# A change to a kernel

A Trainium2 kernel in raw Bass. Each change is traced through the code before it is run; then its result is given, and at the end why.

## The inputs

From the reference program:

~~~python
kernel_name = 'mk_seq_preln_d1_jaxref_r8_5138e8'
_drawn_inputs = setup_inputs
def setup_inputs(seed: int=0):
    np.random.seed(seed)
    _w = jnp.asarray
    def _L0_attn_setup():
        import jax, jax.numpy as jnp
        import numpy as np
        D_MODEL = 128
        NUM_HEADS = 16
        D_H = D_MODEL // NUM_HEADS
        BATCH, SEQ = (4, 256)
        key = jax.random.key(seed)
        kx, kq, kk, kv, ko = jax.random.split(key, 5)
        sigma = (2.0 / (D_MODEL + D_MODEL)) ** 0.5
        def trunc(k):
            return jax.random.truncated_normal(k, -3.0, 3.0, (D_MODEL, D_MODEL), dtype=jnp.float32) * sigma
        return {'x': jax.random.normal(kx, (BATCH, SEQ, D_MODEL), dtype=jnp.float32), 'Wq': trunc(kq), 'Wk': trunc(kk), 'Wv': trunc(kv), 'Wo': trunc(ko)}
    _L0_attn_in = _L0_attn_setup()
    def _L0_ffn_setup():
        import jax, jax.numpy as jnp
        import numpy as np
        BLOCK = 16
        _GRID = jnp.array([0.0, 0.5, 1.0, 1.5, 2.0, 3.0, 4.0, 6.0], dtype=jnp.float32)
        _MID = jnp.array([0.25, 0.75, 1.25, 1.75, 2.5, 3.5, 5.0], dtype=jnp.float32)
        def fp4_quant_dequant(x):
            shape = x.shape
            xb = x.reshape(shape[:-1] + (shape[-1] // BLOCK, BLOCK))
            scale = jnp.max(jnp.abs(xb), axis=-1, keepdims=True) / 6.0
            scale = jnp.maximum(scale, jnp.float32(1e-12))
            xn = xb / scale
            idx = jnp.searchsorted(_MID, jnp.abs(xn))
            q = _GRID[idx] * jnp.sign(xn) * scale
            return q.reshape(shape)
        def fp4_linear(x, w):
            xq = fp4_quant_dequant(x)
            wq = fp4_quant_dequant(w)
            return jnp.einsum('bsk,nk->bsn', xq, wq)
        key = jax.random.key(seed)
        k1, k2, k3, k4 = jax.random.split(key, 4)
        H, I = (128, 352)
        x = jax.random.normal(k1, (4, 512, H), dtype=jnp.float32)
        w_gate = jax.random.normal(k2, (I, H), dtype=jnp.float32) * 0.02
        w_up = jax.random.normal(k3, (I, H), dtype=jnp.float32) * 0.02
        w_down = jax.random.normal(k4, (H, I), dtype=jnp.float32) * 0.02
        return {'x': x, 'w_gate': w_gate, 'w_up': w_up, 'w_down': w_down}
    _L0_ffn_in = _L0_ffn_setup()
    _d = {'L0_attn_x': _L0_attn_in['x'], 'L0_attn_Wq': _L0_attn_in['Wq'], 'L0_attn_Wk': _L0_attn_in['Wk'], 'L0_attn_Wv': _L0_attn_in['Wv'], 'L0_attn_Wo': _L0_attn_in['Wo'], 'L0_ffn_w_gate': _L0_ffn_in['w_gate'], 'L0_ffn_w_up': _L0_ffn_in['w_up'], 'L0_ffn_w_down': _L0_ffn_in['w_down']}
    _x0 = _d['L0_attn_x']
    _d['L0_attn_x'] = jax.random.normal(jax.random.fold_in(jax.random.key(seed), 1), (8, 512, 128), dtype=_x0.dtype)
    del _x0
    return _d
def setup_inputs(seed=0):
    import zlib
    import numpy as np
    out = dict(_drawn_inputs(seed))
    spreads = {}
    factors = {'L0_ffn_w_gate': 5.744, 'L0_ffn_w_up': 5.587, 'L0_ffn_w_down': 5.616}
    for name, (base, spread) in spreads.items():
        noise = np.random.default_rng([zlib.crc32(name.encode()), seed]).standard_normal(out[name].shape)
        drawn = base * np.exp(spread * noise) if base else spread * noise
        out[name] = jnp.asarray(drawn.astype(out[name].dtype))
    for name, factor in factors.items():
        out[name] = (out[name] * factor).astype(out[name].dtype)
    return out
~~~

## The kernel

This version passes the check below. Parts that the changes do not touch are left out, as marked.

~~~python
from contextlib import ExitStack
import concourse.bass as bass
from concourse import mybir
ALU = mybir.AluOpType
ACT = mybir.ActivationFunctionType
AX = mybir.AxisListType.X
F32 = mybir.dt.float32
BF16 = mybir.dt.bfloat16
I32 = mybir.dt.int32
P = 128
B = 8
S = 512
D = 128
H = 16
DH = D // H
NT = S // P
G = 4
NG = H // G
# ... lines 19 to 25 left out
SU = 11
TU = 5
F = 352
BLK = 16
FT = 3
FR = F - (FT - 1) * P
MAGIC = 1.5 * 2.0 ** 22
NUDGE = 1.0 + 2.0 ** -22
TINY = 1e-12
# ... lines 35 to 46 stand in the diff
            continue
        if step in ("S", "split") and not ahead:
# ... lines 49 to 55 stand in the diff
        if step in ("LN1", "LN2") and g != 0:
# ... lines 57 to 65 stand in the diff
SHARED_FIRST = shared_list(True, False)
SHARED_MID = shared_list(False, False)
SHARED_LAST = shared_list(False, True)
def shared_no(b, g, step):
    if isinstance(b, int) and b == 0:
        return SHARED_BEFORE + SHARED_FIRST.index((g, step)) + 1
# ... lines 72 to 78 stand in the diff
    if u < 4:
        return 3, u, 1
# ... lines 81 to 97 left out
def layer(nc, x, w_attn, w_gate, w_up, w_down, out, scratch):
    ctx = ExitStack()
    with ctx:
        def sb(name, shape, dt=F32):
            return ctx.enter_context(nc.sbuf_tensor(name, shape, dt))
        def pb(name, shape, dt=F32):
            return ctx.enter_context(nc.psum_tensor(name, shape, dt))
        def sem(name):
            return ctx.enter_context(nc.semaphore(name))
        xs = sb("xs", [P, B * NT, D])
        wa = sb("wa", [P, 4, D])
        ident = sb("ident", [P, P])
# ... lines 110 to 116 left out
        xn = sb("xn", [P, NT, D])
# ... lines 118 to 122 left out
        shift = sb("shift", [P, NT, 2, G], BF16)
        shrow = sb("shrow", [2 * G, S], BF16)
        vaug = sb("vaug", [P, NT, H, 32])
        pt = sb("pt", [P, 2, 10, S])
        ots = sb("ots", [P, S])
        rden = sb("rden", [P, NT, G])
# ... lines 129 to 134 stand in the diff
        xq = sb("xq", [P, NT * D])
# ... lines 136 to 141 stand in the diff
        inv = sb("inv", [P, NT * F // BLK])
        amaxx = sb("amaxx", [P, NT * D // BLK])
        sclx = sb("sclx", [P, NT * D // BLK])
        invx = sb("invx", [P, NT * D // BLK])
        ptf = pt[:, :, :, :].rearrange("p a k n -> p (a k n)")
        NH = NT * F
        hv, hc, ht = ptf[:, 0:NH], ptf[:, NH:2 * NH], ptf[:, 2 * NH:3 * NH]
        xv, xc, xt_ = ptf[:, 3 * NH:3 * NH + S], ptf[:, 3 * NH + S:3 * NH + 2 * S], ptf[:, 3 * NH + 2 * S:3 * NH + 3 * S]
        st = [pb(f"st{i}", [P, 2 * S]) for i in range(2)]
        sm = [pb(f"sm{i}", [P, S]) for i in range(2)]
        ot = pb("ot", [P, S])
        sh = pb("sh", [P, S])
        shb = sh[:, :].bitcast(BF16)
        x0_loaded, xr_loaded, w_loaded, fw_loaded = sem("x0_loaded"), sem("xr_loaded"), sem("w_loaded"), sem("fw_loaded")
        zeroed, stack_zeroed, consts = sem("zeroed"), sem("stack_zeroed"), sem("consts")
        ln_stats, ln_aggr, eps_added, rstd_ready = sem("ln_stats"), sem("ln_aggr"), sem("eps_added"), sem("rstd_ready")
        xn_ready = sem("xn_ready")
        shared_full, shared_drained = sem("shared_full"), sem("shared_drained")
        hi_ready, rest_ready, mid_ready, lo_ready = sem("hi_ready"), sem("rest_ready"), sem("mid_ready"), sem("lo_ready")
        hi_stored, mid_stored, lo_stored = sem("hi_stored"), sem("mid_stored"), sem("lo_stored")
        stack_loaded = [sem(f"stack_loaded{g}") for g in range(NG)]
        shift_loaded = [sem(f"shift_loaded{g}") for g in range(NG)]
        sm_full, sm_reduced = sem("sm_full"), sem("sm_reduced")
# ... lines 165 to 171 stand in the diff
        xv_dram = x.rearrange("b (t p) d -> p (b t) d", p=P)
        out_v = out.rearrange("b (t p) d -> p b t d", p=P)
        def rows(engine, body):
            body(0, True, False)
            with engine.Fori(1, B - 1) as b:
                body(b, False, False)
            body(B - 1, False, True)
        def wait_apart(engine, semaphore, value, passed):
# ... lines 180 to 185 stand in the diff
                    for side in range(2):
                        wait_apart(sp, ready, 2 * nb + 1 + side, passed_sync)
# ... lines 188 to 192 left out
            def load_stack(nb, g):
# ... lines 194 to 196 left out
                sp.dma_start(qk[0:NR, G * g:G * g + G, :, :].rearrange("r h q n -> r h (q n)"),
                             scratch[nb, G * g:G * g + G, :, :].rearrange("h r n -> r h n")).then_inc(stack_loaded[g], 16)
            def load_shift(b, g):
                wait_apart(sp, shared_drained, shared_no(b, g, "sh"), passed_sync)
                t = (g + 1) % NG
                sp.dma_start(qk[NZ:NS_ROWS, G * t:G * t + G, 0, :], shrow[:, :]).then_inc(shift_loaded[t], 16)
# ... lines 203 to 206 left out
            for t in range(FT):
                n = min(P, F - t * P)
                sp.dma_start(wraw[0:n, t * P:t * P + P], w_gate[t * P:t * P + n, :]).then_inc(fw_loaded, 16)
                sp.dma_start(wraw[0:n, (FT + t) * P:(FT + t) * P + P], w_up[t * P:t * P + n, :]).then_inc(fw_loaded, 16)
            sp.dma_start(wraw[:, 2 * FT * P:], w_down).then_inc(fw_loaded, 16)
# ... lines 212 to 215 left out
            sp.wait_ge(shared_drained, SHARED_BEFORE)
            sp.dma_start(qk[NZ:NS_ROWS, 0:G, 0, :], shrow[:, :]).then_inc(shift_loaded[0], 16)
            def body(b, first, last):
                for g in range(NG):
                    if g == 0:
                        if not first:
                            wait_apart(sp, st_full, b * (NG * TU), passed_sync)
                        load_stack(b, NG - 1)
                    elif not last:
                        wait_apart(sp, st_full, b * (NG * TU) + TU * g, passed_sync)
                        load_stack(b + 1, g - 1)
                    if not (last and g == NG - 1):
                        load_shift(b, g)
                    if g == 0 and not last:
                        store_parts(b + 1)
            rows(sp, body)
        def pool_attention(pool):
# ... lines 233 to 242 left out
            def rstd_of(n):
                wait_apart(pool, ln_aggr, n + 1, passed_pool)
                nc.gpsimd.tensor_scalar(veps[:, :], mv[:, :, 1], EPS, None, ALU.add).then_inc(eps_added, 1)
                wait_apart(pool, eps_added, n + 1, passed_pool)
                nc.gpsimd.tensor_tensor(rstd[:, :], veps[:, :], power[:, :], ALU.pow).then_inc(rstd_ready, 1)
            def split(nb, side):
# ... lines 249 to 272 left out
            def body(b, first, last):
                for g in range(NG):
                    for step, k in slot_order(g, first, last):
                        if step == "T" and k in (1, 3, 4):
                            wait_apart(pool, exp_done, b * (NG * TU) + (TU * g + k + 1), passed_pool)
                            for j in {1: (0,), 3: (1, 3), 4: (2,)}[k]:
                                keep_causal(g, j, b)
                        elif step == "LN1":
                            rstd_of(b + 1)
                        elif step == "Qp":
                            split(b + 1, 0)
                        elif step == "Kp":
                            split(b + 1, 1)
            rows(pool, body)
        def scalar_attention(act):
# ... lines 288 to 292 left out
            def drain(dst, src, no):
                act.wait_ge(shared_full, no)
                nc.scalar.activation(dst, src, ACT.Copy).then_inc(shared_drained, 1)
            drain(xnT[:, :], sh[:, :], 1)
            hi(0, 0, 2)
            hi(0, 1, 3)
            drain(shrow[:, :], shb[0:2 * G, 0:S], 4)
            def body(b, first, last):
                for g in range(NG):
                    for step, k in slot_order(g, first, last):
                        if step == "T":
                            if k == 0 and not (first and g < 2):
                                act.wait_ge(pv_done, b * NG + (g - 1))
                            act.wait_ge(st_full, b * (NG * TU) + (TU * g + k + 1))
                            nc.scalar.activation(pt[:, g % 2, 2 * k:2 * k + 2, :].rearrange("p k n -> p (k n)"),
                                                 st[(TU * g + k) % 2][:, :], ACT.Exp, scale=SCALE).then_inc(exp_done, 1)
                        elif step == "OE":
                            act.wait_ge(pv_done, b * NG + g)
                            nc.scalar.activation(ots[:, :], ot[:, :], ACT.Copy).then_inc(ot_drained, 1)
                        elif step == "sh":
                            act.wait_ge(shift_loaded[g], b * 16 + 16)
                            drain(shrow[:, :], shb[0:2 * G, 0:S], shared_no(b, g, "sh"))
                        elif step == "V":
                            if not first:
                                act.wait_ge(pv_done, b * NG)
                            else:
                                act.wait_ge(zeroed, 3)
                            drain(vaug[:, :, :, 0:DH], sh[:, :].rearrange("p (t h d) -> p t h d", t=NT, h=H),
                                  shared_no(b, g, "V"))
                        elif step == "xT":
                            drain(xnT[:, :], sh[:, :], shared_no(b, g, "xT"))
                        elif step == "Qp":
                            hi(b + 1, 0, shared_no(b, g, "Qp"))
                        elif step == "Kp":
# ... lines 327 to 332 stand in the diff
            drain(onT[:, :], sh[:, :], shared_no(B, 0, "A3T"))
        def vector_attention(dve):
# ... lines 335 to 342 left out
            def ln_b(nb):
                dve.wait_ge(rstd_ready, nb + 1)
                for t in range(NT):
                    last = nc.vector.tensor_scalar(xn[:, t, :], xs[:, NT * nb + t, :], mv[:, t, 0:1], rstd[:, t:t + 1],
                                                   ALU.subtract, ALU.mult)
                last.then_inc(xn_ready, 1)
            def remainder(nb, side):
                dve.wait_ge(hi_ready, 2 * nb + 1 + side)
                if not (isinstance(nb, int) and nb == 0):
                    dve.wait_ge(lo_ready, 2 * nb)
# ... lines 353 to 360 stand in the diff
                                        AX, ALU.max, negate=True).then_inc(sm_reduced, 1)
            def split_shift(slot):
                dve.wait_ge(sm_reduced, slot * SU + SU)
                nmv = nmax[:, :, :]
# ... lines 365 to 382 stand in the diff
            nc.vector.memset(qk[:, 0:H // 2, :, :].bitcast(I32), 0).then_inc(stack_zeroed, 1)
            dve.wait_ge(stack_zeroed, 2)
            nc.vector.memset(qk[NZ:NS_ROWS, :, 1, :], 1.0).then_inc(stack_zeroed, 1)
            remainder(0, 0)
# ... lines 387 to 393 stand in the diff
            def body(b, first, last):
# ... lines 395 to 401 stand in the diff
                        elif step == "LN1":
                            if first:
                                dve.wait_ge(xr_loaded, 16)
                            ln_a(b + 1)
                        elif step == "LN2":
                            ln_b(b + 1)
                        elif step == "Qp":
# ... lines 409 to 420 stand in the diff
                if not (isinstance(no, int) and no == 1):
                    pe.wait_ge(shared_drained, no - 1)
            def transpose_x(nb, no):
                pe.wait_ge(xn_ready, nb + 1)
                claim(no)
                for t in range(NT):
                    last = nc.tensor.transpose(sh[:, t * P:(t + 1) * P], xn[:, t, :], ident[:, :])
                last.then_inc(shared_full, 1)
            def project(side, no):
                claim(no)
                nc.tensor.matmul(sh[:, :], wa[:, side, :], xnT[:, :], start=True, stop=True).then_inc(shared_full, 1)
            def project_v(no):
# ... lines 433 to 436 left out
                last.then_inc(shared_full, 1)
            def max_unit(g, u, n0, parity, first_two):
                i, a0, k = s_unit(u)
                if not (first_two and u < 2):
                    pe.wait_ge(sm_reduced, n0 + (u - 1))
# ... lines 442 to 448 left out
            def exp_unit(g, u, b, first):
                if not (first and g == 0 and u < 2):
                    pe.wait_ge(exp_done, b * (NG * TU) + (TU * g + u - 1))
# ... lines 452 to 459 left out
            def weigh_v(g, j, b):
                pe.wait_ge(mask_done, b * (NG * NT) + (NT * g + MASK_NO[j]))
                for a in range(G):
                    bank, col = t_place(j, a)
                    w = S - P * j
                    last = nc.tensor.matmul(ot[32 * a:32 * a + 32, P * j:S], vaug[:, j, G * g + a, :],
                                            pt[:, g % 2, bank, col:col + w], start=(j == 0), stop=(j == PV_LAST),
# ... lines 467 to 479 stand in the diff
                last.then_inc(shared_full, 1)
            def project_o(no):
                claim(no)
# ... lines 483 to 488 stand in the diff
                claim(no)
                for t in range(NT):
                    last = nc.tensor.transpose(shb[0:2 * G, t * P:(t + 1) * P],
                                               shift[:, t, :, :].rearrange("p r a -> p (r a)"), identb[:, :])
                last.then_inc(shared_full, 1)
# ... lines 494 to 498 left out
            for s0 in range(2):
                pe.wait_ge(stack_loaded[s0], 16)
# ... lines 501 to 504 left out
            def body(b, first, last):
                for g in range(NG):
                    for step, k in slot_order(g, first, last):
# ... lines 508 to 511 left out
                        elif step == "sh":
                            transpose_shift(b * NG + (g + 1), shared_no(b, g, "sh"))
                        elif step == "S":
                            ga = (g + 2) % NG
                            if k == 0:
                                pe.wait_ge(stack_loaded[ga], b * 16 + (16 if g < 2 else 32))
# ... lines 518 to 531 stand in the diff
                            project(0, shared_no(b, g, "Qp"))
# ... lines 533 to 594 stand in the diff
                wait_apart(dve, f_stats, nb + 1, passed_vector)
# ... lines 596 to 639 stand in the diff
                wait_apart(pool, f_aggr, n + 1, passed_pool)
# ... lines 641 to 666 stand in the diff
                    act.wait_ge(gate_full, b * NT + (t + 1))
# ... lines 668 to 694 stand in the diff
                    pe.wait_ge(shared_drained, ATTENTION_USES)
                else:
                    pe.wait_ge(xqT_ready, nb)
# ... lines 698 to 706 stand in the diff
                        pe.wait_ge(h_done, b * NT + (t - 1))
                    o = S * (t % 2)
# ... lines 709 to 723 stand in the diff
                    pe.wait_ge(hqT_ready, b * NT + (t + 1))
                    if t == 0 and not first:
                        pe.wait_ge(y_done, b)
                    for f in range(FT):
                        n = min(P, F - f * P)
                        last = nc.tensor.matmul(ot[:, t * P:(t + 1) * P], hqT[0:n, t % 2, f * P:(f + 1) * P], wdT[0:n, f, :],
                                                start=(f == 0), stop=(f == FT - 1))
# ... lines 731 to 733 left out
                for t in range(NT):
# ... lines 735 to 741 stand in the diff
                sp.dma_start(out_v[:, b, :, :], xs[:, bass.ds(NT * b, NT), :]).then_inc(stored, 16)
            store(0)
            with sp.Fori(1, B) as b:
                store(b)
            sp.wait_ge(stored, 16 * B)
# ... lines 747 to 786 left out
~~~

## The check

Each version is built for the chip and then run in the instruction-level simulator with its race detector on. The run must end, and the outputs must be finite and agree with the reference within bounds. A version can fail by a data race, a semaphore race, a deadlock, NaN or inf, wrong values, a read of memory that it has not written, or a refusal by the build. The simulator fills memory that was never written with NaN and refuses most reads of bytes that still belong to an earlier tile.

## Change 1, to the kernel above

~~~diff
--- before.py
+++ after.py
@@ -35,12 +35,13 @@
 def slot_order(g, first, last):
     ahead = not (last and g >= NG - 2)
     behind = not (first and g == 0)
-    m = {0: ["V", "post", "xT", "Qp", "Kp"], 1: ["A3T", "post", "A3W", None, None],
-         2: [None, "post", None, None, None], 3: [None, "post", None, None, None]}[g]
-    order = [("T", 0), ("OE", 0), ("T", 1), ("sh", 0), ("S", 0), ("LN1", 0), ("S", 1), ("S", 2), ("T", 2),
-             (m[0], 0), ("S", 3), ("S", 4), ("LN2", 0), ("T", 3), ("PV", 0), (m[1], 0), ("S", 5), ("T", 4),
-             ("S", 6), ("S", 7), (m[2], 0), ("PV", 1), ("S", 8), ("PV", 3), (m[3], 0), ("S", 9), ("S", 10),
-             ("split", 0), (m[4], 0), ("PV", 2)]
+    m = {0: ["V", "xT", "Qp"], 1: ["A3T", "Kp", "A3W"], 2: [None, None, None], 3: [None, None, None]}[g]
+    if first and g == NG - 1:
+        m = ["Wg", "Wu", "Wd"]
+    order = [("OE", 0), ("T", 0), ("S", 0), ("T", 1), ("sh", 0), ("LN1", 0), ("S", 1), (m[0], 0), ("T", 2), ("S", 2),
+             ("turn", 0), ("S", 3), ("LN2", 0), ("T", 3), ("S", 4), (m[1], 0), ("WQ", 0), ("PV", 0), ("S", 5), ("T", 4),
+             ("S", 6), ("WQ", 1), ("PV", 1), ("S", 7), (m[2], 0), ("PV", 3), ("S", 8), ("WQ", 2), ("S", 9), ("PV", 2),
+             ("S", 10), ("split", 0)]
     out = []
     for step, k in order:
         if step is None:
@@ -49,7 +50,7 @@
             continue
         if step == "sh" and last and g == NG - 1:
             continue
-        if step in ("OE", "post") and not behind:
+        if step in ("OE", "turn") and not behind:
             continue
         if step in ("A3T", "A3W") and first:
             continue
@@ -57,9 +58,11 @@
             continue
         if step in ("LN1", "LN2", "xT", "Qp", "Kp") and last:
             continue
+        if step == "WQ" and not (first and g > 0):
+            continue
         out.append((step, k))
     return out
-SHARED = ("sh", "V", "post", "xT", "Qp", "Kp", "A3T", "A3W")
+SHARED = ("sh", "V", "xT", "Qp", "Kp", "A3T", "A3W", "Wg", "Wu", "Wd")
 def shared_list(first, last):
     return [(g, s) for g in range(NG) for s, _ in slot_order(g, first, last) if s in SHARED]
 SHARED_BEFORE = 4
@@ -72,7 +75,7 @@
     start = SHARED_BEFORE + len(SHARED_FIRST)
     if isinstance(b, int) and b >= B:
         done = start + (B - 2) * len(SHARED_MID) + len(SHARED_LAST)
-        return done + ["post", "A3T", "A3W"].index(step) + 1
+        return done + ["A3T", "A3W"].index(step) + 1
     steps = SHARED_LAST if isinstance(b, int) and b == B - 1 else SHARED_MID
     return (b - 1) * len(SHARED_MID) + (start + steps.index((g, step)) + 1)
 def s_unit(u):
@@ -129,6 +132,7 @@
         on = sb("on", [P, NT, D])
         onT = sb("onT", [P, S])
         wraw = sb("wraw", [P, 2 * FT * P + F])
+        wtmp = sb("wtmp", [P, 3, 2 * FT * P + F])
         wgT = sb("wgT", [P, F])
         wuT = sb("wuT", [P, F])
         wdT = sb("wdT", [P, FT, D])
@@ -136,6 +140,7 @@
         xqT = sb("xqT", [P, S])
         sg = sb("sg", [P, 2, F])
         hh = sb("hh", [P, NT * F])
+        hq = sb("hq", [P, NT * F])
         hqT = sb("hqT", [P, 2, FT * P])
         amax = sb("amax", [P, NT * F // BLK])
         scl = sb("scl", [P, NT * F // BLK])
@@ -165,7 +170,8 @@
         st_full, exp_done = sem("st_full"), sem("exp_done")
         shift_hi, shift_ready = sem("shift_hi"), sem("shift_ready")
         mask_done, pv_done, ot_drained = sem("mask_done"), sem("pv_done"), sem("ot_drained")
-        rden_ready = sem("rden_ready")
+        ot_turned, rden_ready, on_ready = sem("ot_turned"), sem("rden_ready"), sem("on_ready")
+        w_quant = sem("w_quant")
         y_ready = sem("y_ready")
         passed_vector, passed_pool, passed_sync = sem("passed_vector"), sem("passed_pool"), sem("passed_sync")
         block = ctx.enter_context(nc.Block())
@@ -180,6 +186,34 @@
             engine.wait_ge(semaphore, value)
             if not isinstance(value, int):
                 engine.sem_inc(passed, 1)
+        def bits(ap):
+            return ap.bitcast(I32)
+        def blocks(ap):
+            return ap.rearrange("p (k e) -> p k e", e=BLK)
+        def spread(ap, n):
+            return ap[:, 0:n // BLK].unsqueeze(2).to_broadcast([P, n // BLK, BLK])
+        def quantise_step(i, src, n, am, sc, iv, v, c, t, dst):
+            k = n // BLK
+            am, sc, iv = am[:, 0:k], sc[:, 0:k], iv[:, 0:k]
+            if i == 0:
+                return nc.vector.tensor_reduce(am, blocks(src), AX, ALU.max, apply_absolute_value=True)
+            if i == 1:
+                return nc.vector.tensor_scalar(sc, am, 1.0 / 6.0, TINY, ALU.mult, ALU.max)
+            if i == 2:
+                return nc.vector.tensor_scalar(am, sc, NUDGE, None, ALU.mult)
+            if i == 3:
+                return nc.vector.reciprocal(iv, am)
+            if i == 4:
+                return nc.vector.tensor_tensor(blocks(v), blocks(src), spread(iv, n), ALU.mult)
+            if i == 5:
+                return nc.vector.tensor_scalar(bits(c), bits(v), 0x7F800000, None, ALU.bitwise_and)
+            if i == 6:
+                return nc.vector.tensor_scalar(c, c, 1.0, MAGIC, ALU.max, ALU.mult)
+            if i == 7:
+                return nc.vector.tensor_tensor(t, v, c, ALU.add)
+            if i == 8:
+                return nc.vector.tensor_tensor(v, t, c, ALU.subtract)
+            return nc.vector.tensor_tensor(blocks(dst), blocks(v), spread(sc, n), ALU.mult)
         def sync_attention(sp):
             def store_parts(nb):
                 for part, ready, stored in ((0, hi_ready, hi_stored), (1, mid_ready, mid_stored), (2, lo_ready, lo_stored)):
@@ -327,6 +361,15 @@
                             hi(b + 1, 1, shared_no(b, g, "Kp"))
                         elif step == "A3T":
                             drain(onT[:, :], sh[:, :], shared_no(b, g, "A3T"))
+                        elif step == "Wg":
+                            drain(wgT[:, :], sh[:, 0:F], shared_no(b, g, step))
+                        elif step == "Wu":
+                            drain(wuT[:, :], sh[:, 0:F], shared_no(b, g, step))
+                        elif step == "Wd":
+                            act.wait_ge(shared_full, shared_no(b, g, step))
+                            nc.scalar.activation(wdT[:, 0:FT - 1, :].rearrange("p t d -> p (t d)"), sh[:, 0:(FT - 1) * P], ACT.Copy)
+                            nc.scalar.activation(wdT[0:FR, FT - 1, :], sh[0:FR, (FT - 1) * P:FT * P], ACT.Copy)\
+                                .then_inc(shared_drained, 1)
             rows(act, body)
             act.wait_ge(pv_done, B * NG)
             nc.scalar.activation(ots[:, :], ot[:, :], ACT.Copy).then_inc(ot_drained, 1)
@@ -353,8 +396,11 @@
                 nc.vector.tensor_tensor(rest[:, side, :], sh[:, :], parts[:, side, 0, :], ALU.subtract).then_inc(rest_ready, 1)
                 dve.wait_ge(rest_ready, 2 * nb + 1 + side)
                 dve.sem_inc(shared_drained, 1)
-            def reduce_unit(n0, u, parity):
+            def reduce_unit(slot, u, parity):
                 i, a, k = s_unit(u)
+                n0 = slot * SU
+                if u == 0 and not (isinstance(slot, int) and slot == 0):
+                    dve.wait_ge(shift_ready, slot)
                 dve.wait_ge(sm_full, n0 + (u + 1))
                 w = P * (i + 1)
                 nc.vector.tensor_reduce(nmax[:, i, a:a + k], sm[parity][:, 0:k * w].rearrange("p (k n) -> p k n", k=k),
@@ -365,18 +411,27 @@
                 nc.vector.tensor_copy(shift[:, :, 0, :], nmv).then_inc(shift_hi, 1)
                 dve.wait_ge(shift_hi, slot + 1)
                 nc.vector.tensor_tensor(shift[:, :, 1, :], nmv, shift[:, :, 0, :], ALU.subtract).then_inc(shift_ready, 1)
-            def normalise(g, slot, no):
-                ov = sh[:, :].rearrange("p (t a e) -> p t a e", t=NT, a=G)
-                dve.wait_ge(shared_full, no)
+            def normalise(g, slot):
+                ov = ot[:, :].rearrange("p (t a e) -> p t a e", t=NT, a=G)
+                dve.wait_ge(ot_turned, slot + 1)
                 nc.vector.reciprocal(rden[:, :, :], ov[:, :, :, DH]).then_inc(rden_ready, 1)
                 dve.wait_ge(rden_ready, slot + 1)
                 nc.vector.tensor_tensor(on[:, :, G * DH * g:G * DH * (g + 1)].rearrange("p t (a d) -> p t a d", a=G),
                                         ov[:, :, :, 0:DH], rden[:, :, :].unsqueeze(3).to_broadcast([P, NT, G, DH]),
-                                        ALU.mult).then_inc(shared_drained, 1)
+                                        ALU.mult).then_inc(on_ready, 1)
             def add_x(b, no):
                 dve.wait_ge(shared_full, no)
                 xb = xs[:, bass.ds(NT * b, NT), :]
                 nc.vector.tensor_tensor(xb, xb, sh[:, :].rearrange("p (t d) -> p t d", t=NT), ALU.add).then_inc(shared_drained, 1)
+            def quantise_weights(i):
+                NW = 2 * FT * P + F
+                if i == 0:
+                    dve.wait_ge(fw_loaded, 16 * (2 * FT + 1))
+                for n in (i,) if i < 8 else (8, 9):
+                    if n:
+                        dve.wait_ge(w_quant, n)
+                    quantise_step(n, wraw[:, :], NW, amax, scl, inv, wtmp[:, 0, :], wtmp[:, 1, :], wtmp[:, 2, :],
+                                  wraw[:, :]).then_inc(w_quant, 1)
             dve.wait_ge(x0_loaded, 16)
             ln_a(0)
             ln_b(0)
@@ -387,7 +442,7 @@
             remainder(0, 1)
             for s0 in range(2):
                 for u in range(SU):
-                    reduce_unit(s0 * SU, u, (s0 * SU + u) % 2)
+                    reduce_unit(s0, u, (s0 * SU + u) % 2)
                 if s0 == 1:
                     dve.wait_ge(shared_full, SHARED_BEFORE)
                 split_shift(s0)
@@ -395,7 +450,7 @@
                 for g in range(NG):
                     for step, k in slot_order(g, first, last):
                         if step == "S":
-                            reduce_unit(b * (NG * SU) + SU * (g + 2), k, (SU * g + k) % 2)
+                            reduce_unit(b * NG + (g + 2), k, (SU * g + k) % 2)
                         elif step == "split":
                             dve.wait_ge(shared_full, shared_no(b, g, "sh"))
                             split_shift(b * NG + (g + 2))
@@ -409,12 +464,16 @@
                             remainder(b + 1, 0)
                         elif step == "Kp":
                             remainder(b + 1, 1)
-                        elif step == "post":
-                            normalise((g - 1) % NG, b * NG + (g - 1), shared_no(b, g, "post"))
+                        elif step == "turn":
+                            if g == 1 and not first:
+                                dve.wait_ge(shared_full, shared_no(b, g, "A3T"))
+                            normalise((g - 1) % NG, b * NG + (g - 1))
+                        elif step == "WQ":
+                            quantise_weights(3 * (g - 1) + k)
                         elif step == "A3W":
                             add_x(b - 1, shared_no(b, g, "A3W"))
             rows(dve, body)
-            normalise(NG - 1, B * NG - 1, shared_no(B, 0, "post"))
+            normalise(NG - 1, B * NG - 1)
             add_x(B - 1, shared_no(B, 0, "A3W"))
         def tensor_attention(pe):
             def claim(no):
@@ -467,13 +526,13 @@
                                             skip_group_check=True)
                 if j == PV_LAST:
                     last.then_inc(pv_done, 1)
-            def transpose_o(no, n_drained):
-                pe.wait_ge(ot_drained, n_drained)
-                claim(no)
-                for t in range(NT):
-                    last = nc.tensor.transpose(sh[:, t * P:(t + 1) * P], ots[:, t * P:(t + 1) * P], ident[:, :])
-                last.then_inc(shared_full, 1)
-            def transpose_on(no):
+            def transpose_o(slot):
+                pe.wait_ge(ot_drained, slot + 1)
+                for t in range(NT):
+                    last = nc.tensor.transpose(ot[:, t * P:(t + 1) * P], ots[:, t * P:(t + 1) * P], ident[:, :])
+                last.then_inc(ot_turned, 1)
+            def transpose_on(nb, no):
+                pe.wait_ge(on_ready, nb * NG + NG)
                 claim(no)
                 for t in range(NT):
                     last = nc.tensor.transpose(sh[:, t * P:(t + 1) * P], on[:, t, :], ident[:, :])
@@ -483,6 +542,18 @@
                 for t in range(NT):
                     last = nc.tensor.matmul(sh[:, t * P:(t + 1) * P], onT[:, t * P:(t + 1) * P], wa[:, 3, :],
                                             start=True, stop=True)
+                last.then_inc(shared_full, 1)
+            def turn_weights(step, no):
+                pe.wait_ge(w_quant, 10)
+                claim(no)
+                at = {"Wg": 0, "Wu": FT * P, "Wd": 2 * FT * P}[step]
+                for t in range(FT):
+                    n = min(P, F - t * P)
+                    if step == "Wd":
+                        last = nc.tensor.transpose(sh[0:n, t * P:t * P + P], wraw[:, at + t * P:at + t * P + n], ident[:, :])
+                    else:
+                        last = nc.tensor.transpose(sh[:, t * P:t * P + n], wraw[0:n, at + t * P:at + t * P + P],
+                                                   ident[0:n, 0:n])
                 last.then_inc(shared_full, 1)
             def transpose_shift(slot, no):
                 pe.wait_ge(shift_ready, slot + 1)
@@ -518,14 +589,14 @@
                             max_unit(ga, k, b * (NG * SU) + SU * (g + 2), (SU * g + k) % 2, False)
                         elif step == "PV":
                             if k == 0 and not (first and g == 0):
-                                pe.wait_ge(ot_drained, b * NG + g)
+                                pe.wait_ge(on_ready, b * NG + g)
                             if k == 0 and g == 0:
                                 pe.wait_ge(shared_drained, shared_no(b, g, "V"))
                             weigh_v(g, k, b)
                         elif step == "V":
                             project_v(shared_no(b, g, "V"))
-                        elif step == "post":
-                            transpose_o(shared_no(b, g, "post"), b * NG + g)
+                        elif step == "turn":
+                            transpose_o(b * NG + (g - 1))
                         elif step == "xT":
                             transpose_x(b + 1, shared_no(b, g, "xT"))
                         elif step == "Qp":
@@ -533,62 +604,28 @@
                         elif step == "Kp":
                             project(1, shared_no(b, g, "Kp"))
                         elif step == "A3T":
-                            transpose_on(shared_no(b, g, "A3T"))
+                            transpose_on(b - 1, shared_no(b, g, "A3T"))
                         elif step == "A3W":
                             project_o(shared_no(b, g, "A3W"))
+                        elif step in ("Wg", "Wu", "Wd"):
+                            turn_weights(step, shared_no(b, g, step))
             rows(pe, body)
-            transpose_o(shared_no(B, 0, "post"), B * NG)
-            transpose_on(shared_no(B, 0, "A3T"))
+            transpose_o(B * NG - 1)
+            transpose_on(B - 1, shared_no(B, 0, "A3T"))
             project_o(shared_no(B, 0, "A3W"))
         ATTENTION_USES = shared_no(B, 0, "A3W")
-        w_quant, w_quantised, w_turned, w_copied = sem("w_quant"), sem("w_quantised"), sem("w_turned"), sem("w_copied")
         f_stats, f_aggr, f_eps, f_rstd, f_norm = sem("f_stats"), sem("f_aggr"), sem("f_eps"), sem("f_rstd"), sem("f_norm")
+        x_sum, x_rounded = sem("x_sum"), sem("x_rounded")
         x_quant, xq_ready, xqT_full, xqT_ready = sem("x_quant"), sem("xq_ready"), sem("xqT_full"), sem("xqT_ready")
         gate_full, silu_done, h_done = sem("gate_full"), sem("silu_done"), sem("h_done")
         h_quant, h_magic, h_sum, h_rounded, hq_ready = sem("h_quant"), sem("h_magic"), sem("h_sum"), sem("h_rounded"), sem("hq_ready")
         hqT_full, hqT_ready, down_full, y_done, stored = sem("hqT_full"), sem("hqT_ready"), sem("down_full"), sem("y_done"), sem("stored")
-        XQ = 10
-        HQ = 7
-        def bits(ap):
-            return ap.bitcast(I32)
-        def blocks(ap):
-            return ap.rearrange("p (k e) -> p k e", e=BLK)
-        def spread(ap, n):
-            return ap.unsqueeze(2).to_broadcast([P, n // BLK, BLK])
-        def quantise_head(dve, chain, at, src, n, am, sc, iv, v, c):
-            k = n // BLK
-            am, sc, iv = am[:, 0:k], sc[:, 0:k], iv[:, 0:k]
-            nc.vector.tensor_reduce(am, blocks(src), AX, ALU.max, apply_absolute_value=True).then_inc(chain, 1)
-            dve.wait_ge(chain, at + 1)
-            nc.vector.tensor_scalar(sc, am, 1.0 / 6.0, TINY, ALU.mult, ALU.max).then_inc(chain, 1)
-            dve.wait_ge(chain, at + 2)
-            nc.vector.tensor_scalar(am, sc, NUDGE, None, ALU.mult).then_inc(chain, 1)
-            dve.wait_ge(chain, at + 3)
-            nc.vector.reciprocal(iv, am).then_inc(chain, 1)
-            dve.wait_ge(chain, at + 4)
-            nc.vector.tensor_tensor(blocks(v), blocks(src), spread(iv, n), ALU.mult).then_inc(chain, 1)
-            dve.wait_ge(chain, at + 5)
-            nc.vector.tensor_scalar(bits(c), bits(v), 0x7F800000, None, ALU.bitwise_and).then_inc(chain, 1)
-            dve.wait_ge(chain, at + 6)
-            nc.vector.tensor_scalar(c, c, 1.0, MAGIC, ALU.max, ALU.mult).then_inc(chain, 1)
-        def ffn_rows(engine, body):
-            body(0, True, False)
-            with engine.Fori(1, B - 1) as b:
-                body(b, False, False)
-            body(B - 1, False, True)
+        def x_norm():
+            return xn[:, :, :].rearrange("p t d -> p (t d)")
         def vector_ffn(dve):
-            NW = 2 * FT * P + F
-            wv, wc, wt = ptf[:, 0:NW], ptf[:, NW:2 * NW], ptf[:, 2 * NW:3 * NW]
-            dve.wait_ge(fw_loaded, 16 * (2 * FT + 1))
-            dve.wait_ge(pv_done, B * NG)
-            quantise_head(dve, w_quant, 0, wraw[:, :], NW, amax, scl, inv, wv, wc)
-            dve.wait_ge(w_quant, 7)
-            nc.vector.tensor_tensor(wt, wv, wc, ALU.add).then_inc(w_quant, 1)
-            dve.wait_ge(w_quant, 8)
-            nc.vector.tensor_tensor(wv, wt, wc, ALU.subtract).then_inc(w_quant, 1)
-            dve.wait_ge(w_quant, 9)
-            nc.vector.tensor_tensor(blocks(wraw[:, :]), blocks(wv), spread(scl[:, 0:NW // BLK], NW), ALU.mult).then_inc(w_quantised, 1)
-            def front(nb):
+            XARGS = (x_norm(), S, amaxx, sclx, invx, xv, xc, xt_, xq[:, :])
+            HARGS = (hh[:, :], NH, amax, scl, inv, hv, hc, ht, hq[:, :])
+            def x_stats(nb):
                 for t in range(NT):
                     last = nc.vector.bn_stats(stats[:, t, :], xs[:, NT * nb + t, :])
                 last.then_inc(f_stats, 1)
@@ -596,44 +633,65 @@
                 for t in range(NT):
                     last = nc.vector.bn_aggr(mv[:, t, :], stats[:, t, :])
                 last.then_inc(f_aggr, 1)
+            def x_quotients(nb):
                 dve.wait_ge(f_rstd, nb + 1)
                 for t in range(NT):
                     last = nc.vector.tensor_scalar(xn[:, t, :], xs[:, NT * nb + t, :], mv[:, t, 0:1], rstd[:, t:t + 1],
                                                    ALU.subtract, ALU.mult)
                 last.then_inc(f_norm, 1)
                 dve.wait_ge(f_norm, nb + 1)
-                at = nb * 9
-                src = xn[:, :, :].rearrange("p t d -> p (t d)")
-                quantise_head(dve, x_quant, at, src, S, amaxx, sclx, invx, xv, xc)
-                dve.wait_ge(x_quant, at + 7)
-                nc.vector.tensor_tensor(xt_, xv, xc, ALU.add).then_inc(x_quant, 1)
-                dve.wait_ge(x_quant, at + 8)
-                nc.vector.tensor_tensor(xv, xt_, xc, ALU.subtract).then_inc(x_quant, 1)
-                dve.wait_ge(x_quant, at + 9)
+                for i in range(7):
+                    if i:
+                        dve.wait_ge(x_quant, nb * 7 + i)
+                    quantise_step(i, *XARGS).then_inc(x_quant, 1)
+            def x_scaled(nb):
+                dve.wait_ge(x_rounded, nb + 1)
                 if not (isinstance(nb, int) and nb == 0):
                     dve.wait_ge(xqT_full, nb)
-                nc.vector.tensor_tensor(blocks(xq[:, :]), blocks(xv), spread(sclx[:, 0:S // BLK], S), ALU.mult).then_inc(xq_ready, 1)
+                quantise_step(9, *XARGS).then_inc(xq_ready, 1)
+            def h_steps(b, steps):
+                for i in steps:
+                    if i:
+                        dve.wait_ge(h_quant, b * 7 + i)
+                    quantise_step(i, *HARGS).then_inc(h_quant, 1)
+            def h_scaled(b):
+                dve.wait_ge(h_rounded, b + 1)
+                if not (isinstance(b, int) and b == 0):
+                    dve.wait_ge(hqT_full, b * NT)
+                quantise_step(9, *HARGS).then_inc(hq_ready, 1)
             def finish(b):
                 dve.wait_ge(down_full, b + 1)
                 yb = xs[:, bass.ds(NT * b, NT), :]
                 nc.vector.tensor_tensor(yb, yb, ot[:, :].rearrange("p (t d) -> p t d", t=NT), ALU.add).then_inc(y_done, 1)
-            front(0)
+            dve.wait_ge(pv_done, B * NG)
+            x_stats(0)
+            x_quotients(0)
+            x_scaled(0)
+            x_stats(1)
             def body(b, first, last):
-                if not first:
-                    dve.wait_ge(hqT_full, b * NT)
                 for t in range(NT):
                     dve.wait_ge(silu_done, b * NT + (t + 1))
                     nc.vector.tensor_tensor(hh[:, F * t:F * t + F], sg[:, t % 2, :], st[1][:, S * (t % 2):S * (t % 2) + F],
                                             ALU.mult).then_inc(h_done, 1)
+                if not first:
+                    h_scaled(b - 1)
                 dve.wait_ge(h_done, b * NT + NT)
-                quantise_head(dve, h_quant, b * HQ, hh[:, :], NH, amax, scl, inv, hv, hc)
+                h_steps(b, range(4))
+                if not last:
+                    x_quotients(b + 1)
+                h_steps(b, range(4, 7))
+                if not last:
+                    x_scaled(b + 1)
                 if not first:
                     finish(b - 1)
-                if not last:
-                    front(b + 1)
-                dve.wait_ge(h_rounded, b + 1)
-                nc.vector.tensor_tensor(blocks(hh[:, :]), blocks(hv), spread(scl[:, 0:NH // BLK], NH), ALU.mult).then_inc(hq_ready, 1)
-            ffn_rows(dve, body)
+                if not (last or (isinstance(b, int) and b == B - 2)):
+                    x_stats(b + 2)
+            body(0, True, False)
+            with dve.Fori(1, B - 2) as b:
+                body(b, False, False)
+            body(B - 2, False, False)
+            body(B - 1, False, True)
+            h_scaled(B - 1)
             finish(B - 1)
         def pool_ffn(pool):
             def rstd_of(n):
@@ -641,26 +699,42 @@
                 nc.gpsimd.tensor_scalar(veps[:, :], mv[:, :, 1], EPS, None, ALU.add).then_inc(f_eps, 1)
                 wait_apart(pool, f_eps, n + 1, passed_pool)
                 nc.gpsimd.tensor_tensor(rstd[:, :], veps[:, :], power[:, :], ALU.pow).then_inc(f_rstd, 1)
-            rstd_of(0)
-            def body(b, first, last):
-                pool.wait_ge(h_quant, b * HQ + HQ)
+            def round_x(nb):
+                pool.wait_ge(x_quant, nb * 7 + 7)
+                nc.gpsimd.tensor_tensor(xt_, xv, xc, ALU.add).then_inc(x_sum, 1)
+                pool.wait_ge(x_sum, nb + 1)
+                nc.gpsimd.tensor_tensor(xv, xt_, xc, ALU.subtract).then_inc(x_rounded, 1)
+            def round_h(b):
+                pool.wait_ge(h_quant, b * 7 + 7)
                 nc.gpsimd.tensor_tensor(ht, hv, hc, ALU.add).then_inc(h_sum, 1)
-                if not last:
-                    rstd_of(b + 1)
                 pool.wait_ge(h_sum, b + 1)
                 nc.gpsimd.tensor_tensor(hv, ht, hc, ALU.subtract).then_inc(h_rounded, 1)
-            ffn_rows(pool, body)
+            rstd_of(0)
+            round_x(0)
+            rstd_of(1)
+            def body(b, first, last):
+                if not last:
+                    round_x(b + 1)
+                round_h(b)
+                if not (last or (isinstance(b, int) and b == B - 2)):
+                    rstd_of(b + 2)
+            body(0, True, False)
+            with pool.Fori(1, B - 2) as b:
+                body(b, False, False)
+            body(B - 2, False, False)
+            body(B - 1, False, True)
         def scalar_ffn(act):
-            act.wait_ge(w_turned, 1)
-            nc.scalar.activation(wgT[:, :], st[0][:, 0:F], ACT.Copy)
-            nc.scalar.activation(wuT[:, :], st[0][:, S:S + F], ACT.Copy)
-            nc.scalar.activation(wdT[:, 0:FT - 1, :].rearrange("p t d -> p (t d)"), st[1][:, 0:(FT - 1) * P], ACT.Copy)
-            nc.scalar.activation(wdT[0:FR, FT - 1, :], st[1][0:FR, (FT - 1) * P:FT * P], ACT.Copy).then_inc(w_copied, 1)
             def turned_x(nb):
                 act.wait_ge(xqT_full, nb + 1)
                 if not (isinstance(nb, int) and nb == 0):
                     act.wait_ge(gate_full, nb * NT)
                 nc.scalar.activation(xqT[:, :], sh[:, :], ACT.Copy).then_inc(xqT_ready, 1)
+            def turned_h(b):
+                for t in range(NT):
+                    act.wait_ge(hqT_full, b * NT + (t + 1))
+                    nc.scalar.activation(hqT[:, t % 2, 0:(FT - 1) * P], sm[t % 2][:, 0:(FT - 1) * P], ACT.Copy)
+                    nc.scalar.activation(hqT[0:FR, t % 2, (FT - 1) * P:], sm[t % 2][0:FR, (FT - 1) * P:FT * P], ACT.Copy)\
+                        .then_inc(hqT_ready, 1)
             turned_x(0)
             def body(b, first, last):
                 for t in range(NT):
@@ -668,27 +742,13 @@
                     if not (first and t < 2):
                         act.wait_ge(h_done, b * NT + (t - 1))
                     nc.scalar.activation(sg[:, t % 2, :], st[0][:, S * (t % 2):S * (t % 2) + F], ACT.Silu).then_inc(silu_done, 1)
+                if not first:
+                    turned_h(b - 1)
                 if not last:
                     turned_x(b + 1)
-                for t in range(NT):
-                    act.wait_ge(hqT_full, b * NT + (t + 1))
-                    nc.scalar.activation(hqT[:, t % 2, 0:(FT - 1) * P], sm[t % 2][:, 0:(FT - 1) * P], ACT.Copy)
-                    nc.scalar.activation(hqT[0:FR, t % 2, (FT - 1) * P:], sm[t % 2][0:FR, (FT - 1) * P:FT * P], ACT.Copy)\
-                        .then_inc(hqT_ready, 1)
-            ffn_rows(act, body)
+            rows(act, body)
+            turned_h(B - 1)
         def tensor_ffn(pe):
-            pe.wait_ge(w_quantised, 1)
-            pe.wait_ge(exp_done, B * NG * TU)
-            for w in range(2):
-                for t in range(FT):
-                    n = min(P, F - t * P)
-                    nc.tensor.transpose(st[0][:, w * S + t * P:w * S + t * P + n], wraw[0:n, (w * FT + t) * P:(w * FT + t + 1) * P],
-                                        ident[0:n, 0:n])
-            for t in range(FT):
-                n = min(P, F - t * P)
-                last = nc.tensor.transpose(st[1][0:n, t * P:(t + 1) * P], wraw[:, 2 * FT * P + t * P:2 * FT * P + t * P + n],
-                                           ident[:, :])
-            last.then_inc(w_turned, 1)
             def turn_x(nb):
                 pe.wait_ge(xq_ready, nb + 1)
                 if isinstance(nb, int) and nb == 0:
@@ -698,9 +758,7 @@
                 for t in range(NT):
                     last = nc.tensor.transpose(sh[:, t * P:(t + 1) * P], xq[:, t * P:(t + 1) * P], ident[:, :])
                 last.then_inc(xqT_full, 1)
-            turn_x(0)
-            pe.wait_ge(w_copied, 1)
-            def body(b, first, last):
+            def gate_up(b, first):
                 pe.wait_ge(xqT_ready, b + 1)
                 for t in range(NT):
                     if not (first and t < 2):
@@ -709,15 +767,14 @@
                     nc.tensor.matmul(st[0][:, o:o + F], xqT[:, t * P:(t + 1) * P], wgT[:, :], start=True, stop=True)
                     nc.tensor.matmul(st[1][:, o:o + F], xqT[:, t * P:(t + 1) * P], wuT[:, :], start=True, stop=True)\
                         .then_inc(gate_full, 1)
-                if not last:
-                    turn_x(b + 1)
+            def down_row(b, first):
                 pe.wait_ge(hq_ready, b + 1)
                 def turn_h(t):
                     if not (first and t < 2):
                         pe.wait_ge(hqT_ready, b * NT + (t - 1))
                     for f in range(FT):
                         n = min(P, F - f * P)
-                        last = nc.tensor.transpose(sm[t % 2][0:n, f * P:(f + 1) * P], hh[:, F * t + f * P:F * t + f * P + n],
+                        last = nc.tensor.transpose(sm[t % 2][0:n, f * P:(f + 1) * P], hq[:, F * t + f * P:F * t + f * P + n],
                                                    ident[:, :])
                     last.then_inc(hqT_full, 1)
                 def down(t):
@@ -735,7 +792,21 @@
                     if t + 1 < NT:
                         turn_h(t + 1)
                     down(t)
-            ffn_rows(pe, body)
+            pe.wait_ge(exp_done, B * NG * TU)
+            pe.wait_ge(sm_reduced, B * NG * SU)
+            turn_x(0)
+            gate_up(0, True)
+            turn_x(1)
+            gate_up(1, False)
+            down_row(0, True)
+            turn_x(2)
+            with pe.Fori(2, B - 1) as b:
+                gate_up(b, False)
+                down_row(b - 1, False)
+                turn_x(b + 1)
+            gate_up(B - 1, False)
+            down_row(B - 2, False)
+            down_row(B - 1, False)
         def sync_ffn(sp):
             def store(b):
                 wait_apart(sp, y_done, b + 1, passed_sync)
~~~

### Trace

1. The hunks, in order.
- `slot_order`: new lists `m`; in the first row's group 3, `m = ["Wg", "Wu", "Wd"]`. "post" becomes "turn", "Kp" moves to g=1, and three "WQ" steps appear.
- "WQ" filter: kept only when `first and g > 0`. `SHARED` loses "post" and gains the weight steps; `shared_no` for b >= B loses "post".
- SBUF: `wtmp` [P, 3, 1120] and `hq` [P, 1408], both F32.
- Semaphores: `ot_turned`, `on_ready`, `w_quant` moved up; later `x_sum`, `x_rounded`.
- `quantise_step`: ten Vector instructions selected by index.
- ScalarE: drains for Wg, Wu, Wd from `sh`.
- VectorE: `reduce_unit` takes a slot and waits `shift_ready`; `normalise` reads bank `ot`; `quantise_weights` is added.
- TensorE: `transpose_o` writes `ot`; `transpose_on` waits `on_ready`; `turn_weights` is added.
- FFN: weight block removed, x and h work reordered over VectorE and GpSimd, `hq` replaces in-place `hh`, rows skewed on TensorE.

2. Space: the growth is 13440 + 5632 = 19072 bytes per partition. Several declarations (lines 110 to 116, 118 to 122) are left out, so the total cannot be formed. The printed large tiles include `pt` at 40960, `xs` at 16384, `vaug` at 8192, `hh` at 5632 and `wraw` at 4480. Nothing printed shows the 208 KiB of usable space exceeded.

3. `ot` hand-over, first trips. At b=0, g=1, ScalarE's OE waits `pv_done` >= 1 and copies `ot` to `ots`, giving `ot_drained` = 1. TensorE's `transpose_o(0)` waits `ot_drained` >= 1 and writes `ot`, giving `ot_turned` = 1. `normalise(0, 0)` waits `ot_turned` >= 1, reads `ot` twice and raises `on_ready` to 1. PV in g=1 with k=0 waits `on_ready` >= 1 before it writes `ot`. Could OE overwrite `ots` while the transpose reads it? The next OE waits `pv_done` >= 2, which follows `on_ready` >= 1 and hence `ot_turned`. That closes.

4. `on` reuse. `transpose_on(0, ...)` at b=1, g=1 waits `on_ready` >= 4. At b=1, g=0, the turn writes group 3, which is that fourth value. The g=1 turn writes group 0 of the next row only after `dve.wait_ge(shared_full, shared_no(b, g, "A3T"))`. On TensorE, A3T precedes "turn" in g=1, so that wait does not block itself.

5. `reduce_unit` at slot 2, u=0 waits `shift_ready` >= 2. The two slots before the loop raise it to 2. The wait orders the rewriting of `nmax` behind `split_shift`'s reads, and closes.

6. "Kp" at g=1 for b=0: does SP block something needed sooner? SP in g=0 issues `load_stack(0, 3)` and `load_shift(0, 0)` before `store_parts(1)`, which waits for both sides. S in g=1 needs `stack_loaded[3]` >= 16, already issued. The "sh" of g=1 on ScalarE needs `shift_loaded[1]` >= 16, from `load_shift(0, 0)`. TensorE, ScalarE, VectorE and GpSimd can therefore reach Kp without SP advancing further. It closes.

7. WQ indices. `quantise_weights(3 * (g - 1) + k)` gives 0, 1, 2 in g=1; 3, 4, 5 in g=2; 6, 7, 8 in g=3. Index 8 runs steps 8 and 9 together. Each step adds 1 to `w_quant`. After g=2 the value is 6; it reaches 10 only after the WQ with k=2 in g=3. Each step n waits `w_quant` >= n, so the chain is ordered on VectorE; the Trainium skill's VectorE page says queue order alone does not make such a read-after-write safe, and these waits supply it. Whether the unused rows of `wraw` are cleared lies in lines left out. `amax` has 88 columns for 70 blocks, so it fits.

8. Where does TensorE ask for 10? `turn_weights` begins with `pe.wait_ge(w_quant, 10)`. In g=3 of the first row the order is OE, T0, S0, T1, sh, S1, Wg, T2, S2, turn, S3, T3, S4, Wu, WQ0, PV0, S5, T4, S6, WQ1, PV1, S7, Wd, PV3, S8, WQ2, and on. The question is whether VectorE can reach WQ2 while TensorE stands at Wg.

9. VectorE in that group. S0 calls `reduce_unit(0 * 4 + 5, 0, ...)`, with slot 5 and n0 = 55. S0 waits `sm_full` >= 56 and S1 waits >= 57. VectorE has no branch for Wg or T2, so next it meets S2, with `dve.wait_ge(sm_full, n0 + (u + 1))` = 58. `ahead` is true because `last` is false, so S2 is not filtered away.

10. Who raises `sm_full` to 58? TensorE's `max_unit` at S2 of the same group: two slots before the loop give 22, groups 0 to 2 give 33 more, and S0 and S1 give 57. TensorE's S2 comes after Wg in its list. TensorE is at `w_quant` >= 10 with the value 6, and VectorE is at `sm_full` >= 58 with the value 57. The remaining four increments of `w_quant` come only from VectorE steps behind S2. No other engine increments either in the printed code.

11. Can queue behaviour open the ring? The Trainium skill's TensorE page allows only LDWEIGHTS to be pulled ahead; MATMULs stay in program order, so S2's matmul cannot overtake. The PSUM page describes the VectorE queue as strict FIFO, so WQ0 cannot pass S2. Is TensorE's list perhaps emitted in another order? The printed `for step, k in slot_order(g, first, last)` drives the S, Wg and turn branches in turn. The cycle is therefore fixed in every schedule.

12. Remaining places, briefly. ScalarE's Wg drain waits on `shared_full`, which TensorE never raises. In the FFN, `x_quant` and `h_quant` advance 7 a row and the GpSimd rounding waits for 7, 14 and so on; `hq` is rewritten only behind `hqT_full` >= b * NT. `gate_up(1)` needs `h_done` from row 0, available before `h_scaled(0)`. These run after the blocked group and cannot come first.

13. Ranking. The certain fault is the ring between TensorE's wait for ten quantisation steps at Wg and VectorE's wait for S2's maxima, at b=0, g=3. Groups 0 to 2 show no unordered access in the steps tested. The forecast is that the run stops in the first row, with the two engines waiting on each other.

Verdict before the run: it deadlocks (chance of passing: 3 in 100).

### Result

The version deadlocked.

~~~text
DeadlockException: Deadlock detected!
simulate(): machine quiescent with 27 timeline(s) still parked — deadlock:
  core 0 I-1303: parked on SemWait { wait: SyncWait { sync_type: semaphore, id: 129, ant_name: Some("sm_full"), wait_mode: sem_ge_imm, wait_value: Some(58), wait_reg: None }, receive_overhead_ns: 7 }
  core 0 I-149: parked on SemWait { wait: SyncWait { sync_type: semaphore, id: 131, ant_name: Some("st_full"), wait_mode: sem_ge_reg, wait_value: None, wait_reg: Some("SP_tmp_146") }, receive_overhead_ns: 0 }
  core 0 I-2543: parked on SemWait { wait: SyncWait { sync_type: semaphore, id: 141, ant_name: Some("w_quant"), wait_mode: sem_ge_imm, wait_value: Some(10), wait_reg: None }, receive_overhead_ns: 12 }
[cut]
~~~

## Trying a fix

Steps 8 to 10 found it. I-2543 waits `w_quant` >= 10, as Wg does; I-1303 waits `sm_full` >= 58, as S2 does. The `m = ["Wg", "Wu", "Wd"]` line sets it off. All three turns must follow WQ2; WQ then keeps its groups and orderings.

~~~diff
--- before.py
+++ after.py
@@ -37,10 +37,9 @@
     behind = not (first and g == 0)
     m = {0: ["V", "xT", "Qp"], 1: ["A3T", "Kp", "A3W"], 2: [None, None, None], 3: [None, None, None]}[g]
-    if first and g == NG - 1:
-        m = ["Wg", "Wu", "Wd"]
+    w = ["Wg", "Wu", "Wd"] if first and g == NG - 1 else [None, None, None]
     order = [("OE", 0), ("T", 0), ("S", 0), ("T", 1), ("sh", 0), ("LN1", 0), ("S", 1), (m[0], 0), ("T", 2), ("S", 2),
              ("turn", 0), ("S", 3), ("LN2", 0), ("T", 3), ("S", 4), (m[1], 0), ("WQ", 0), ("PV", 0), ("S", 5), ("T", 4),
-             ("S", 6), ("WQ", 1), ("PV", 1), ("S", 7), (m[2], 0), ("PV", 3), ("S", 8), ("WQ", 2), ("S", 9), ("PV", 2),
-             ("S", 10), ("split", 0)]
+             ("S", 6), ("WQ", 1), ("PV", 1), ("S", 7), (m[2], 0), ("PV", 3), ("S", 8), ("WQ", 2), ("S", 9),
+             (w[0], 0), ("PV", 2), (w[1], 0), ("S", 10), (w[2], 0), ("split", 0)]
     out = []
     for step, k in order:
~~~

VectorE needs TensorE only up to S9 before it has passed WQ2, and Wg now follows S9, so `w_quant` reaches 10. The three uses still follow "sh" within the first row, so `SHARED_FIRST` keeps its length and `shared_no` renumbers nothing. No memory is added. The remaining risk is a fault behind the old stop: the new `ot` hand-over in later rows, the unused rows of `wraw`, or the skewed FFN, parts of which rest on lines left out. Chance of passing: 80 in 100.

The patched version passed the check.

The run confirms that the ring is gone and that nothing hidden behind it fails the check; the patched version was not run on a chip. The patch cures the fault and gives up the turns' spread over the group's earlier slots. "All three turns must follow WQ2" is stricter than needed: with WQ in its places, the turns need only follow S8 in the list, because VectorE then reaches WQ2 while TensorE stands at Wg; posting all ten increments before Wg would serve too. "only up to S9" is false: before WQ2, VectorE needs TensorE only up to S8.

## Why change 1 failed

The deciding rule comes from the code: one engine's wait must not need an increment that lies, on another engine, behind a wait for the first engine's later work. Before the change, the weights were quantised after attention in `vector_ffn`, where no step of the chain waited for TensorE work behind `w_quantised`.

A chip would hang too: the Trainium skill keeps MATMULs in program order and calls the VectorE queue strict FIFO (not run).

The trace in hindsight. The forecast of the trace was right. Steps 8 to 10 decided it, and they hold.

Step 10's count of one `sm_full` increment per unit rests on left-out lines of `max_unit`; the printed 58 fits it. Step 6 depended on the left-out bodies of `split` and `hi`. Its doubt is settled: SP is parked on `st_full` with a register value, so it had left the first row and with it `store_parts(1)`. Step 2 could form no space total; the failing version was built and simulated, so it fitted. Step 12's FFN order was not reached in the first run, but the patched version keeps those lines and passed.

To carry over. When a chain of steps is spread over the slots of a shared schedule and another engine waits for its full count, count the increments posted before that wait, and check whether any remaining one sits behind a wait on the waiting engine's later work.
